# A change to a kernel

A Trainium2 kernel in Tile for eight cores. Each change is traced through the code before it is run; then its result is given, and at the end why.

## The inputs

From the reference program:

~~~python
kernel_name = 'mk_sandwich_d1_jaxref_r4_3895c6'
_drawn_inputs = setup_float32
def setup_float32(seed: int=0):
    np.random.seed(seed)
    _w = jnp.asarray
    def _L0_attn_setup():
        import jax, jax.numpy as jnp
        import numpy as np
        import math
        B, S, D = (4, 512, 256)
        H = 16
        HD = D // H
        DL = 64
        LAMBDA_DECAY = 0.01
        key = jax.random.key(0)
        ks = jax.random.split(key, 8)
        sc = lambda fan_in: 1.0 / math.sqrt(fan_in)
        return {'x': jax.random.normal(ks[0], (B, S, D), dtype=jnp.float32), 'W_q': jax.random.normal(ks[1], (D, D), dtype=jnp.float32) * sc(D), 'W_k': jax.random.normal(ks[2], (D, D), dtype=jnp.float32) * sc(D), 'W_v': jax.random.normal(ks[3], (D, D), dtype=jnp.float32) * sc(D), 'W_o': jax.random.normal(ks[4], (D, D), dtype=jnp.float32) * sc(D), 'W_down_kv': jax.random.normal(ks[5], (D, DL), dtype=jnp.float32) * sc(D), 'W_up_k': jax.random.normal(ks[6], (DL, D), dtype=jnp.float32) * sc(DL), 'W_up_v': jax.random.normal(ks[7], (DL, D), dtype=jnp.float32) * sc(DL)}
    _L0_attn_in = _L0_attn_setup()
    def _L0_ffn_setup():
        import jax, jax.numpy as jnp
        import numpy as np
        HIDDEN = 256
        N_ROUTED = 16
        N_SHARED = 2
        TOP_K = 2
        MID_R = HIDDEN // 4
        MID_S = HIDDEN // 2
        key = jax.random.key(0)
        ks = jax.random.split(key, 8)
        s = 0.02
        return {'x': jax.random.normal(ks[0], (2, 256, HIDDEN), dtype=jnp.float32), 'router_w': jax.random.normal(ks[1], (HIDDEN, N_ROUTED), dtype=jnp.float32) * s, 'wg_r': jax.random.normal(ks[2], (N_ROUTED, HIDDEN, MID_R), dtype=jnp.float32) * s, 'wu_r': jax.random.normal(ks[3], (N_ROUTED, HIDDEN, MID_R), dtype=jnp.float32) * s, 'wd_r': jax.random.normal(ks[4], (N_ROUTED, MID_R, HIDDEN), dtype=jnp.float32) * s, 'wg_s': jax.random.normal(ks[5], (N_SHARED, HIDDEN, MID_S), dtype=jnp.float32) * s, 'wu_s': jax.random.normal(ks[6], (N_SHARED, HIDDEN, MID_S), dtype=jnp.float32) * s, 'wd_s': jax.random.normal(ks[7], (N_SHARED, MID_S, HIDDEN), dtype=jnp.float32) * s}
    _L0_ffn_in = _L0_ffn_setup()
    _d = {'L0_attn_x': _L0_attn_in['x'], 'L0_attn_W_q': _L0_attn_in['W_q'], 'L0_attn_W_k': _L0_attn_in['W_k'], 'L0_attn_W_v': _L0_attn_in['W_v'], 'L0_attn_W_o': _L0_attn_in['W_o'], 'L0_attn_W_down_kv': _L0_attn_in['W_down_kv'], 'L0_attn_W_up_k': _L0_attn_in['W_up_k'], 'L0_attn_W_up_v': _L0_attn_in['W_up_v'], 'L0_ffn_router_w': _L0_ffn_in['router_w'], 'L0_ffn_wg_r': _L0_ffn_in['wg_r'], 'L0_ffn_wu_r': _L0_ffn_in['wu_r'], 'L0_ffn_wd_r': _L0_ffn_in['wd_r'], 'L0_ffn_wg_s': _L0_ffn_in['wg_s'], 'L0_ffn_wu_s': _L0_ffn_in['wu_s'], 'L0_ffn_wd_s': _L0_ffn_in['wd_s']}
    _x0 = _d['L0_attn_x']
    _d['L0_attn_x'] = jax.random.normal(jax.random.fold_in(jax.random.key(0), 1), (2, 2048, 256), dtype=_x0.dtype)
    del _x0
    return _d
def setup_float32(seed=0):
    import zlib
    import numpy as np
    out = dict(_drawn_inputs(seed))
    spreads = {}
    factors = {}
    for name, (base, spread) in spreads.items():
        noise = np.random.default_rng([zlib.crc32(name.encode()), seed]).standard_normal(out[name].shape)
        drawn = base * np.exp(spread * noise) if base else spread * noise
        out[name] = jnp.asarray(drawn.astype(out[name].dtype))
    for name, factor in factors.items():
        out[name] = (out[name] * factor).astype(out[name].dtype)
    return out
def setup_inputs():
    return {k: jnp.asarray(v).astype(jnp.bfloat16) for k, v in setup_float32(0).items()}
~~~

## The kernel

This version passes the check below.

~~~python
import math
from contextlib import ExitStack
import ml_dtypes
import numpy as np
import concourse.bass as bass
from concourse import mybir
F32 = mybir.dt.float32
BF = mybir.dt.bfloat16
U32 = mybir.dt.uint32
ALU = mybir.AluOpType
ACTF = mybir.ActivationFunctionType
AX = mybir.AxisListType
LAM = 0.01
EPS = 1e-5
def input_shard_spec():
    return {"L0_attn_x": ("core_a", None, None)}
def _tables():
    t = np.zeros((4, 128, 12), np.float32)
    lq = math.log(1.0 / 16.0)
    for c in range(4):
        for p in range(128):
            before = p % 32 < 16
            row = [-LAM, lq] if before else [LAM, -LAM * 511 + lq]
            row += [LAM, -LAM * 511] if before else [-LAM, 0.0]
            row += [math.exp(LAM * 511) if before else 0.0, 0.0 if before else math.exp(LAM * 511)]
            for r in (1, 2, 3):
                if c + r < 4:
                    row.append(0.0 if before else math.exp(-LAM * (512 * r - 511)))
                else:
                    row.append(math.exp(-LAM * (512 * (4 - r) - 511)) if before else 0.0)
            t[c, p, : len(row)] = row
    return t
def kernel(tc, ins, outs):
    nc = tc.nc
    np_bf = ml_dtypes.bfloat16
    x = ins["L0_attn_x"]
    out = outs[0]
    tab_d = nc.inline_tensor(_tables(), name="facs")
    ident_d = nc.inline_tensor(np.eye(128).astype(np_bf), name="ident_bf")
    identf_d = nc.inline_tensor(np.eye(128).astype(np.float32), name="ident_f32")
    jj, ii = np.meshgrid(np.arange(128), np.arange(128), indexing="ij")
    dm_d = nc.inline_tensor(np.exp(-2 * LAM * np.maximum(jj - ii, 0)).astype(np.float32), name="dmat")
    sel = np.zeros((16, 8, 128), np.float32)
    for m in range(8):
        sel[2 * m, m, :64] = 1
        sel[2 * m + 1, m, 64:] = 1
    sel_d = nc.inline_tensor(sel.reshape(16, 1024).astype(np_bf), name="selmat")
    with ExitStack() as es:
        wp = es.enter_context(tc.sbuf_pool(name="wp", bufs=1))
        sb = es.enter_context(tc.sbuf_pool(name="sb", bufs=2))
        pp = es.enter_context(tc.sbuf_pool(name="pp", bufs=4))
        work = [0.0]
        def mm(o, lhsT, rhs, **kw):
            k, m = lhsT.shape[0], lhsT.free_size() if hasattr(lhsT, "free_size") else int(np.prod(lhsT.shape[1:]))
            work[0] += int(np.prod(o.shape[1:])) * k / 128 * m / 128
            nc.tensor.matmul(o, lhsT=lhsT, rhs=rhs, **kw)
        def tr(o, i, idt):
            work[0] += int(np.prod(o.shape[1:])) * i.shape[0] / 128
            nc.tensor.transpose(o, i, idt)
        def W(shape, dt, name):
            return wp.tile(shape, dt, name=name)
        xs = [W([128, 4, 256], BF, f"x{r}") for r in range(4)]
        pid = nc.sync.partition_id()
        def load_x(r):
            nc.sync.dma_start(
                out=xs[r][:],
                in_=x[0, bass.ds(((pid + r) % 4) * 512, 512), :].rearrange("(a p) d -> p a d", p=128),
            )
        wk = W([128, 2, 256], BF, "wk")
        wv = W([128, 2, 256], BF, "wv")
        wq = W([128, 2, 256], BF, "wq")
        wd = W([128, 2, 64], BF, "wd")
        wuk = W([64, 256], BF, "wuk")
        wuv = W([64, 256], BF, "wuv")
        ident = W([128, 128], BF, "ident")
        identf = W([128, 128], F32, "identf")
        tab = W([128, 12], F32, "tab")
        dm = W([128, 1, 128], F32, "dm")
        load_x(0)
        nc.scalar.dma_start(out=wk[:], in_=ins["L0_attn_W_k"][:, :].rearrange("(k p) d -> p k d", p=128))
        nc.scalar.dma_start(out=wv[:], in_=ins["L0_attn_W_v"][:, :].rearrange("(k p) d -> p k d", p=128))
        nc.scalar.dma_start(out=ident[:], in_=ident_d[:, :])
        nc.sync.dma_start(
            out=tab[:], in_=tab_d[bass.ds(pid % 4, 1), :, :].rearrange("a p f -> p (a f)")
        )
        nc.scalar.dma_start(out=wd[:], in_=ins["L0_attn_W_down_kv"][:, :].rearrange("(k p) d -> p k d", p=128))
        nc.scalar.dma_start(out=wq[:], in_=ins["L0_attn_W_q"][:, :].rearrange("(k p) d -> p k d", p=128))
        nc.sync.dma_start(out=wuk[:], in_=ins["L0_attn_W_up_k"][:, :])
        nc.sync.dma_start(out=wuv[:], in_=ins["L0_attn_W_up_v"][:, :])
        load_x(1)
        nc.sync.dma_start(out=dm[:, 0, :], in_=dm_d[:, :])
        load_x(2)
        load_x(3)
        wo = W([128, 2, 256], BF, "wo")
        rw = W([128, 2, 16], BF, "rw")
        wg = W([128, 2, 1280], BF, "wg")
        wu = W([128, 2, 1280], BF, "wu")
        wdn = W([128, 10, 256], BF, "wdn")
        selt = W([16, 1024], BF, "selt")
        nc.sync.dma_start(out=identf[:], in_=identf_d[:, :])
        nc.sync.dma_start(out=wo[:], in_=ins["L0_attn_W_o"][:, :].rearrange("(k p) n -> p k n", p=128))
        nc.sync.dma_start(out=rw[:], in_=ins["L0_ffn_router_w"][:, :].rearrange("(k p) e -> p k e", p=128))
        for dst, r_, s_ in ((wg, "L0_ffn_wg_r", "L0_ffn_wg_s"), (wu, "L0_ffn_wu_r", "L0_ffn_wu_s")):
            for k in range(2):
                nc.sync.dma_start(
                    out=dst[:, k, 0:1024].rearrange("p (e m) -> p e m", m=64),
                    in_=ins[r_][:, k * 128 : (k + 1) * 128, :].rearrange("e p m -> p e m"),
                )
                nc.sync.dma_start(
                    out=dst[:, k, 1024:1280].rearrange("p (e m) -> p e m", m=128),
                    in_=ins[s_][:, k * 128 : (k + 1) * 128, :].rearrange("e p m -> p e m"),
                )
        nc.sync.dma_start(
            out=wdn[:, 0:8, :],
            in_=ins["L0_ffn_wd_r"][:, :, :].rearrange("e m d -> (e m) d").rearrange("(t p) d -> p t d", p=128),
        )
        nc.sync.dma_start(out=wdn[:, 8:10, :], in_=ins["L0_ffn_wd_s"][:, :, :].rearrange("n p d -> p n d"))
        nc.sync.dma_start(out=selt[:], in_=sel_d[:, :])
        es.enter_context(
            tc.manual_schedule(
                engines={
                    mybir.EngineType.PE,
                    mybir.EngineType.Activation,
                    mybir.EngineType.DVE,
                    mybir.EngineType.Pool,
                }
            )
        )
        zero = W([128, 128], BF, "zero")
        nc.gpsimd.memset(zero[:], 0.0)
        mhalf = W([128, 4], F32, "mhalf")
        nc.vector.memset(mhalf[:], -0.5)
        warm = W([128, 4], F32, "warm")
        io512 = W([128, 512], F32, "io512")
        nc.gpsimd.iota(io512[:], pattern=[[1, 512]], base=0, channel_multiplier=0, allow_small_or_imprecise_dtypes=True)
        io16 = io512[:, 0:16]
        facq = W([128, 512], F32, "facq")
        fack = W([128, 512], F32, "fack")
        vs = W([128, 16, 16, 32], BF, "vs")
        qs = W([128, 4, 512], BF, "qs")
        kp = W([128, 4, 512], BF, "kp")
        km = W([128, 4, 512], BF, "km")
        ko = W([128, 4, 3, 512], BF, "ko")
        def banks(pool):
            def get(dt=F32):
                return pool.tile([128, 512 if dt == F32 else 1024], dt, name="w", tag="w")[:]
            return get
        def dup(ap):
            p = ap.shape[0]
            n = ap.shape[1] // 16
            return ap.rearrange("p (h d) -> p h d", d=16).unsqueeze(2).to_broadcast([p, n, 2, 16])
        def stats(blocks, name):
            n = len(blocks)
            st = sb.tile([128, n, 6], F32, name=name + "st", tag=f"st{n}", bufs=4)
            mv = sb.tile([128, n, 2], F32, name=name + "mv", tag=f"mv{n}", bufs=8)
            for i in range(n):
                nc.vector.bn_stats(st[:, i, :], blocks[i])
            for i in range(n):
                nc.vector.bn_aggr(mv[:, i, :], st[:, i, :])
            ve = sb.tile([128, n], F32, name=name + "ve", tag=f"ve{n}", bufs=4)
            nc.vector.tensor_scalar(ve[:], mv[:, :, 1], EPS, None, op0=ALU.add)
            rs = sb.tile([128, n], F32, name=name + "rs", tag=f"rs{n}", bufs=8)
            nc.gpsimd.tensor_tensor(rs[:], ve[:], mhalf[:, 0:n], op=ALU.pow)
            return mv, rs
        xns = [W([128, 4, 256], BF, f"xn{r}") for r in range(4)]
        xnT = [W([128, 2, 512], BF, f"xnT{r}") for r in range(4)]
        xst = {}
        def x_stats(r, half):
            xst[r, half] = stats([xs[r][:, 2 * half + i, :] for i in range(2)], "x")
        def x_norm(r, a, eng):
            mv, rs = xst[r, a // 2]
            i = a % 2
            eng.tensor_scalar(
                xns[r][:, a, :], xs[r][:, a, :], mv[:, i, 0:1], rs[:, i : i + 1], op0=ALU.subtract, op1=ALU.mult
            )
        def x_trans(r, half, bk, copy):
            p = bk(BF)
            for k in range(2):
                for i in range(2):
                    a = 2 * half + i
                    tr(
                        p[:, k * 256 + i * 128 : k * 256 + i * 128 + 128], xns[r][:, a, k * 128 : (k + 1) * 128], ident[:]
                    )
            copy(
                xnT[r][:, :, half * 256 : half * 256 + 256],
                p[:, 0:512].rearrange("p (k n) -> p k n", k=2),
            )
        wck = W([128, 2, 512], BF, "wck")
        wcv = W([128, 2, 256], BF, "wcv")
        wqd = W([128, 2, 512], BF, "wqd")
        def proj(p, w, r, g, c0, c1):
            for k in range(2):
                mm(
                    p[:, 0 : c1 - c0],
                    lhsT=w[:, k, g * 128 : (g + 1) * 128],
                    rhs=xnT[r][:, k, c0:c1],
                    start=k == 0,
                    stop=k == 1,
                )
        def k_out(dst, p, c0, c1, col):
            nc.vector.scalar_tensor_tensor(
                dst, p, tab[:, col : col + 1], fack[:, c0:c1], op0=ALU.mult, op1=ALU.mult
            )
        def prep_k0(g, bk):
            p = bk()
            proj(p, wck, 0, g, 0, 512)
            k_out(kp[:, g, 0:256], p[:, 0:256], 0, 256, 4)
            k_out(km[:, g, 128:512], p[:, 128:512], 128, 512, 5)
        def prep_k0_rest(g, bk):
            p = bk()
            proj(p, wck, 0, g, 256, 512)
            k_out(kp[:, g, 256:512], p[:, 0:256], 256, 512, 4)
        def prep_k(r, g, bk):
            p = bk()
            proj(p, wck, r, g, 0, 512)
            k_out(ko[:, g, r - 1, :], p, 0, 512, 5 + r)
        def prep_q(g0, half, bk):
            p = bk()
            c = slice(half * 256, half * 256 + 256)
            for g in range(2):
                proj(p[:, g * 256 : (g + 1) * 256], wqd, 0, g0 + g, c.start, c.stop)
            nc.vector.tensor_tensor(
                qs[:, g0 : g0 + 2, c],
                p.rearrange("p (g n) -> p g n", g=2),
                facq[:, c].unsqueeze(1).to_broadcast([128, 2, 256]),
                op=ALU.mult,
            )
        def prep_v(r, half, bk, copy):
            p = bk()
            for a in range(4):
                for k in range(2):
                    mm(
                        p[:, a * 128 : (a + 1) * 128],
                        lhsT=xnT[r][:, k, a * 128 : (a + 1) * 128],
                        rhs=wcv[:, k, half * 128 : half * 128 + 128],
                        start=k == 0,
                        stop=k == 1,
                    )
            copy(
                vs[:, 4 * r : 4 * r + 4, 8 * half : 8 * half + 8, 0:16],
                p.rearrange("p (a h d) -> p a h d", a=4, d=16),
            )
        units = [
            [(a, g) for g in (0, 1) for a in (0, 1)],
            [(a, g) for g in (2, 3) for a in (0, 1)],
            [(2, g) for g in range(4)],
            [(3, g) for g in range(4)],
        ]
        order = []
        for u, pairs in enumerate(units):
            if u < 2:
                order += [(a, g, r, h) for r in range(4) for a, g in pairs for h in range(4)]
            else:
                order += [(a, g, r, h) for a, g in pairs for r in range(4) for h in range(4)]
        slot = {ag: (u, i) for u, pairs in enumerate(units) for i, ag in enumerate(pairs)}
        tiles = []
        while order:
            n = 3 - len(tiles) % 2
            tiles.append(order[:n])
            order = order[n:]
        accs = {}
        def qk(ps, t, ti):
            n = 3 - ti % 2
            s = ps.tile([128, n, 512], F32, name="s", tag=f"s{n}")
            pt = pp.tile([128, n, 512], BF, name="p", tag=f"p{n}")
            for kk in range(4):
                for i, (a, g, r, h) in enumerate(t):
                    rows = slice(32 * h, 32 * h + 32)
                    cols = slice(kk * 128, kk * 128 + 128)
                    if r == 0:
                        kt = (kp if kk <= a else km)[rows, g, cols]
                    else:
                        kt = ko[rows, g, r - 1, cols]
                    mm(
                        s[:, i, cols], lhsT=kt, rhs=qs[rows, g, a * 128 : (a + 1) * 128], start=True, stop=True
                    )
            own = [i for i, (a, g, r, h) in enumerate(t) if r == 0]
            while own:
                n = sum(1 for i in own if t[i][0] == t[own[0]][0])
                a, i = t[own[0]][0], own[0]
                v = s[:, i : i + n, a * 128 : (a + 1) * 128]
                nc.vector.tensor_tensor(v, v, dm[:].to_broadcast([128, n, 128]), op=ALU.mult)
                own = own[n:]
            nc.scalar.activation(pt[:, 0 : len(t), :], s[:, 0 : len(t), :], ACTF.Exp)
            return pt
        ready = {}
        def keep_warm(acc):
            for h in range(4):
                mm(
                    acc[32 * h : 32 * h + 32, :],
                    lhsT=zero[:, 0:32],
                    rhs=wck[:, 0, :],
                    start=False,
                    stop=False,
                    skip_group_check=True,
                )
        credit = [0.0]
        def pace():
            credit[0] = min(credit[0] + work[0] - 1200, 600)
            work[0] = 0
            if credit[0] < -256 and accs and not flushed[0]:
                keep_warm(accs[max(accs)])
                credit[0] += work[0]
                work[0] = 0
            flushed[0] = False
        ready = {}
        left = {u: 16 for u in range(4)}
        flushed = [False]
        def pv(t, pt, pool):
            for i, b in enumerate(t):
                a, g, r, h = b
                ready.setdefault((a, g, r), {})[h] = pt[:, i, :]
                if len(ready[a, g, r]) < 4:
                    continue
                u, c = slot[a, g]
                if u not in accs:
                    accs[u] = pool.tile([128, 512], F32, name="acc", tag="acc")
                    mm(accs[u][:], lhsT=zero[:], rhs=wck[:, 0, :], start=True, stop=False, skip_group_check=True)
                for kk in range(4):
                    for hh, p in ready[a, g, r].items():
                        mm(
                            accs[u][32 * hh : 32 * hh + 32, c * 128 : (c + 1) * 128],
                            lhsT=vs[:, 4 * r + kk, 4 * g + hh, :],
                            rhs=p[:, kk * 128 : (kk + 1) * 128],
                            start=False,
                            stop=(r, kk) == (3, 3),
                            skip_group_check=True,
                        )
                del ready[a, g, r]
                left[u] -= 1
                if u == 3 and r == 3:
                    yield u, [(a, g)]
                elif left[u] == 0:
                    flushed[0] = True
                    yield u, units[u]
        osb = [W([128, 256], BF, f"o_{a}") for a in range(4)]
        def norm(u, pairs, bk):
            c0, n = slot[pairs[0]][1], len(pairs)
            t = sb.tile([128, 512], F32, name="u", tag="u")
            nc.vector.tensor_copy(t[:, 0 : n * 128], accs[u][:, c0 * 128 : (c0 + n) * 128])
            yield
            p = bk()
            for i in range(n):
                tr(p[:, i * 128 : (i + 1) * 128], t[:, i * 128 : (i + 1) * 128], identf[:])
            v = p[:, 0 : n * 128].rearrange("p (h d) -> p h d", d=32)
            rc = sb.tile([128, 16], F32, name="rc", tag="rc")
            nc.vector.reciprocal(rc[:, 0 : 4 * n], v[:, :, 16])
            by = {}
            for i, (a, g) in enumerate(pairs):
                by.setdefault(a, []).append((i, g))
            for a, l in by.items():
                st = l[1][0] - l[0][0] if len(l) > 1 else 1
                m = len(l)
                i0, g0 = l[0]
                vv = p.rearrange("p (c h d) -> p c h d", h=4, d=32)[:, i0 : i0 + st * (m - 1) + 1 : st, :, 0:16]
                rr = rc[:].rearrange("p (c h) -> p c h", h=4)[:, i0 : i0 + st * (m - 1) + 1 : st, :]
                nc.vector.tensor_tensor(
                    osb[a][:, g0 * 64 : (g0 + m) * 64].rearrange("p (c h d) -> p c h d", h=4, d=16),
                    vv,
                    rr.unsqueeze(3).to_broadcast([128, m, 4, 16]),
                    op=ALU.mult,
                )
            yield
        def post(a, bk, tail):
            def T(shape, dt, name):
                return W(shape, dt, f"{name}_{a}")
            p = bk(BF)
            for k in range(2):
                tr(p[:, k * 128 : (k + 1) * 128], osb[a][:, k * 128 : (k + 1) * 128], ident[:])
            oT = T([128, 2, 128], BF, "oT")
            nc.vector.tensor_copy(oT[:].rearrange("p k n -> p (k n)"), p[:, 0:256])
            yield
            y = bk()[:, 0:256]
            for k in range(2):
                mm(y, lhsT=oT[:, k, :], rhs=wo[:, k, :], start=k == 0, stop=k == 1)
            mv1, rs1 = stats([y], "y")
            yield
            x1s = T([128, 256], F32, "x1s")
            nc.vector.scalar_tensor_tensor(x1s[:], y, rs1[:, 0:1], xs[0][:, a, :], op0=ALU.mult, op1=ALU.add)
            mv, rs = stats([x1s[:]], "z")
            yield
            x2 = T([128, 256], BF, "x2")
            nc.vector.tensor_scalar(x2[:], x1s[:], mv[:, 0, 0:1], rs[:, 0:1], op0=ALU.subtract, op1=ALU.mult)
            nb = T([128, 1], F32, "nb")
            nc.vector.tensor_tensor(nb[:], mv1[:, 0, 0:1], rs1[:, 0:1], op=ALU.mult)
            yield
            p = bk(BF)
            for k in range(2):
                tr(p[:, k * 128 : (k + 1) * 128], x2[:, k * 128 : (k + 1) * 128], ident[:])
            x2T = T([128, 2, 128], BF, "x2T")
            nc.vector.tensor_copy(x2T[:].rearrange("p k n -> p (k n)"), p[:, 0:256])
            yield
            def mid(w, m, cnt):
                p = bk()
                for i in range(cnt):
                    for k in range(2):
                        mm(
                            p[:, i * 128 : (i + 1) * 128],
                            lhsT=w[:, k, (m + i) * 128 : (m + i + 1) * 128],
                            rhs=x2T[:, k, :],
                            start=k == 0,
                            stop=k == 1,
                        )
                return p[:, 0 : cnt * 128]
            def gate(m, cnt):
                gp = mid(wg, m, cnt)
                w = cnt * 128
                th = sb.tile([128, 512], F32, name="th", tag="th")
                nc.scalar.activation(th[:, 0:w], gp, ACTF.Tanh, scale=0.5)
                t1 = sb.tile([128, 512], BF, name="t1", tag="t1")
                nc.vector.scalar_tensor_tensor(t1[:, 0:w], th[:, 0:w], 1.0, gp, op0=ALU.add, op1=ALU.mult)
                return t1[:, 0:w]
            hT = T([128, 10, 128], BF, "hT")
            lp = bk()[:, 0:16]
            for k in range(2):
                mm(lp, lhsT=x2T[:, k, :], rhs=rw[:, k, :], start=k == 0, stop=k == 1)
            mx = T([128, 1], F32, "mx")
            nc.vector.reduce_max(mx[:], lp, axis=AX.X)
            e = T([128, 16], F32, "e")
            nc.vector.tensor_scalar(e[:], lp, mx[:, 0:1], None, op0=ALU.subtract)
            nc.scalar.activation(e[:], e[:], ACTF.Exp)
            t1 = gate(8, 2)
            yield
            up = mid(wu, 8, 2)
            nc.vector.scalar_tensor_tensor(
                hT[:, 8:10, :].rearrange("p a n -> p (a n)"), t1, 0.5, up, op0=ALU.mult, op1=ALU.mult
            )
            top = T([128, 8], F32, "top")
            idx = T([128, 8], U32, "idx")
            sm = T([128, 1], F32, "sm")
            den = T([128, 1], F32, "den")
            idf = T([128, 2], F32, "idf")
            wt = T([128, 2], F32, "wt")
            nc.vector.max_with_indices(top[:], idx[:], e[:])
            nc.vector.reduce_sum(sm[:], e[:], axis=AX.X)
            nc.vector.reduce_sum(den[:], top[:, 0:2], axis=AX.X)
            nc.vector.tensor_copy(idf[:], idx[:, 0:2])
            if not tail:
                yield
            nc.vector.scalar_tensor_tensor(den[:], sm[:], 1e-9, den[:], op0=ALU.mult, op1=ALU.add)
            nc.vector.reciprocal(den[:], den[:])
            nc.vector.tensor_scalar(wt[:], top[:, 0:2], den[:, 0:1], 0.5, op0=ALU.mult, op1=ALU.mult)
            cb = T([128, 2, 16], BF, "cb")
            for j in range(2):
                nc.vector.tensor_scalar(
                    cb[:, j, :], io16, idf[:, j : j + 1], wt[:, j : j + 1], op0=ALU.is_equal, op1=ALU.mult
                )
            comb = T([128, 16], BF, "comb")
            nc.vector.tensor_tensor(comb[:], cb[:, 0, :], cb[:, 1, :], op=ALU.add)
            combT = T([16, 128], BF, "combT")
            yield
            t2s = []
            for m in (0, 4):
                t1 = gate(m, 4)
                if m == 4:
                    p = bk(BF)
                    tr(p[0:16, 0:128], comb[:], ident[:])
                    nc.vector.tensor_copy(combT[:], p[0:16, 0:128])
                yield
                up = mid(wu, m, 4)
                t2 = sb.tile([128, 512], BF, name="t2", tag=f"t2{m}")
                nc.vector.tensor_tensor(t2[:], t1, up, op=ALU.mult)
                t2s.append(t2)
                yield
            for m in (0, 4):
                cp = bk()
                for i in range(4):
                    mm(
                        cp[:, i * 128 : (i + 1) * 128],
                        lhsT=selt[:, (m + i) * 128 : (m + i + 1) * 128],
                        rhs=combT[:, :],
                        start=True,
                        stop=True,
                    )
                nc.vector.tensor_tensor(
                    hT[:, m : m + 4, :].rearrange("p a n -> p (a n)"), t2s[m // 4][:], cp, op=ALU.mult
                )
                yield
            y = bk()[:, 0:256]
            for j, m in enumerate((8, 9, 0, 1, 2, 3, 4, 5, 6, 7)):
                mm(y, lhsT=hT[:, m, :], rhs=wdn[:, m, :], start=j == 0, stop=j == 9)
                if j == 5:
                    yield
            mv2, rs2 = stats([y], "y")
            yield
            t0 = T([128, 256], F32, "t0")
            nc.vector.scalar_tensor_tensor(t0[:], y, rs2[:, 0:1], x1s[:], op0=ALU.mult, op1=ALU.add)
            nc.vector.scalar_tensor_tensor(nb[:], mv2[:, 0, 0:1], rs2[:, 0:1], nb[:], op0=ALU.mult, op1=ALU.add)
            fin = T([128, 256], BF, "fin")
            nc.vector.tensor_scalar(fin[:], t0[:], nb[:, 0:1], None, op0=ALU.subtract)
            every = T([128, 8, 256], BF, "every")
            with tc.collective(replica_groups=[list(range(8))], shared_outs=[every[:]], sems=1) as cc:
                (recv,) = cc.sems
                cc.remote_dma_broadcast_einops(every[:], fin[:], remote_sem=recv, repeat="R p f -> S p R f")
                cc.wait_inc(recv, 16, acquire=[every[:]])
            o = out[:, :, :].rearrange("z s d -> (z s) d").rearrange("(r a p) d -> p r a d", r=8, p=128)
            nc.sync.dma_start(out=o[:, :, a, :], in_=every[:])
            yield
        V, S, G = nc.vector, nc.scalar, nc.gpsimd
        with tc.psum_pool(name="pw", bufs=7) as pw:
            bk = banks(pw)
            S.activation(warm[:], mhalf[:], ACTF.Exp)
            pj = bk()
            def warmup(n):
                for _ in range(n):
                    mm(
                        pj[:, 0:256], lhsT=wk[:, 0, 0:128], rhs=wv[:, 0, :], start=True, stop=True, skip_group_check=True
                    )
            def wq_dup(k):
                S.copy(wqd[:, k, :].rearrange("p (h t d) -> p h t d", t=2, d=16), dup(wq[:, k, :]))
            wkvT = W([128, 2, 256], BF, "wkvT")
            p = bk()
            for dt_ in range(2):
                for k in range(2):
                    o = p[:, dt_ * 256 + k * 128 : dt_ * 256 + (k + 1) * 128]
                    mm(o, lhsT=wk[:, k, dt_ * 128 : (dt_ + 1) * 128], rhs=ident[:], start=True, stop=False)
                    mm(o, lhsT=wv[:, k, dt_ * 128 : (dt_ + 1) * 128], rhs=ident[:], start=False, stop=True)
            S.copy(wkvT[:].rearrange("p a b -> p (a b)"), p)
            S.activation(fack[:], io512[:], ACTF.Exp, bias=tab[:, 3:4], scale=tab[:, 2:3])
            x_stats(0, 0)
            x_stats(0, 1)
            wcT = W([64, 256], BF, "wcT")
            warmup(2)
            p = bk()
            for dt_ in range(2):
                mm(p[0:64, 0:256], lhsT=wd[:, dt_, :], rhs=wkvT[:, dt_, :], start=dt_ == 0, stop=dt_ == 1)
            S.copy(wcT[:], p[0:64, 0:256])
            S.activation(facq[:], io512[:], ACTF.Exp, bias=tab[:, 1:2], scale=tab[:, 0:1])
            warmup(2)
            pw0, pw1, pwv = bk(), bk(), bk()
            mm(pw0, lhsT=wcT[:, 0:128], rhs=dup(wuk[:]), start=True, stop=True)
            mm(pw1, lhsT=wcT[:, 128:256], rhs=dup(wuk[:]), start=True, stop=True)
            S.copy(wck[:, 0, :], pw0)
            for a in range(4):
                x_norm(0, a, V)
            wq_dup(0)
            x_trans(0, 0, bk, S.copy)
            S.copy(wck[:, 1, :], pw1)
            x_trans(0, 1, bk, V.tensor_copy)
            for k in range(2):
                mm(
                    pwv[:, k * 256 : (k + 1) * 256], lhsT=wcT[:, k * 128 : (k + 1) * 128], rhs=wuv[:], start=True, stop=True
                )
            wq_dup(1)
            G.memset(vs[:, 0:4, :, 16:32], 1.0)
            x_stats(1, 0)
            prep_k0(0, bk)
            prep_q(0, 0, bk)
            for _ in range(3):
                mm(pj, lhsT=zero[:], rhs=wck[:, 0, :], start=True, stop=True, skip_group_check=True)
            x_stats(1, 1)
            S.copy(wcv[:].rearrange("p k n -> p (k n)"), pwv)
        for a in range(4):
            x_norm(1, a, G)
        G.memset(vs[:, 4:8, :, 16:32], 1.0)
        bg = []
        def at(pos, f, *args):
            bg.append((pos, lambda: f(*args)))
        def chain(*gs):
            for g_ in gs:
                yield from g_
        def one(pool, tag):
            def get(dt=F32):
                return pool.tile([128, 512 if dt == F32 else 1024], dt, name=tag, tag=tag)[:]
            return get
        gens = []
        pend = []
        def drain():
            t, pt = pend.pop(0)
            for u, pairs in pv(t, pt, ps):
                nrm = norm(u, pairs, one(ps, "m0"))
                next(nrm)
                gens.append(nrm)
                if u == 1:
                    gens[-1] = chain(nrm, post(0, one(ps, "m0"), False))
                    gens.append(post(1, one(ps, "m1"), False))
                elif u == 2:
                    gens[-1] = chain(nrm, post(2, one(ps, "m0"), False))
        def step(i):
            if len(gens) > i and next(gens[i], 1) == 1:
                gens.pop(i)
        with tc.psum_pool(name="ps", bufs=1, reuse_waits="tile") as ps:
            turn = [0]
            def bk(dt=F32):
                turn[0] ^= 1
                return one(ps, f"m{turn[0]}")(dt)
            def x_half(r, half):
                x_stats(r, half)
                for a in range(2):
                    x_norm(r, 2 * half + a, G)
                if half:
                    G.memset(vs[:, 4 * r : 4 * r + 4, :, 16:32], 1.0)
            VC = V.tensor_copy
            at(0, prep_k0, 1, bk)
            at(1, prep_v, 0, 0, bk, VC)
            for r in (1, 2, 3):
                b = 6.4 * r
                if r < 3:
                    at(b - 5, x_half, r + 1, 0)
                    at(b - 4, x_half, r + 1, 1)
                at(b - 4.4, x_trans, r, 0, bk, VC)
                at(b - 3.4, x_trans, r, 1, bk, VC)
                at(b - 2.4, prep_k, r, 0, bk)
                at(b - 1, prep_k, r, 1, bk)
                at(b + 0.2, prep_v, r, 0, bk, VC)
            at(18, prep_q, 2, 0, bk)
            at(20, prep_k0, 2, bk)
            at(22, prep_k0, 3, bk)
            at(24, prep_v, 0, 1, bk, VC)
            for r in (1, 2, 3):
                b = 25.6 + 6.4 * r
                at(b - 4.4, prep_k, r, 2, bk)
                at(b - 2.4, prep_k, r, 3, bk)
                at(b - 0.5, prep_v, r, 1, bk, VC)
            for g in range(4):
                at(42 + 2 * g, prep_k0_rest, g, bk)
            for g in range(2):
                at(43 + 2 * g, prep_q, 2 * g, 1, bk)
            bg.sort(key=lambda e: e[0])
            for ti, t in enumerate(tiles):
                pend.append((t, qk(ps, t, ti)))
                while bg and bg[0][0] <= ti:
                    bg.pop(0)[1]()
                step(0)
                if ti % 2:
                    step(1)
                if len(pend) > 2:
                    drain()
                pace()
            while pend:
                drain()
            for gen in gens:
                for _ in gen:
                    pass
        with tc.psum_pool(name="pt", bufs=7, reuse_waits="tile") as ptail:
            for _ in post(3, banks(ptail), True):
                pass
~~~

## The check

Each version is built for the chip and then run in the instruction-level simulator with its race detector on. The run must end, and the outputs must be finite and agree with the reference within bounds. A version can fail by a data race, a semaphore race, a deadlock, NaN or inf, wrong values, a read of memory that it has not written, or a refusal by the build. The simulator fills memory that was never written with NaN and refuses most reads of bytes that still belong to an earlier tile. Tile gives a tile its slot at its first write; tiles of one tag take their slots in the order in which the code first writes them, while other ready work may be reordered; a deadlock over slots is found when the kernel is built.

## Change 1, to the kernel above

~~~diff
--- before.py
+++ after.py
@@ -336,7 +336,7 @@
         osb = [W([128, 256], BF, f"o_{a}") for a in range(4)]
         def norm(u, pairs, bk):
             c0, n = slot[pairs[0]][1], len(pairs)
-            t = sb.tile([128, 512], F32, name="u", tag="u")
+            t = sb.tile([128, 512], F32, name="u", tag="u", bufs=5)
             nc.vector.tensor_copy(t[:, 0 : n * 128], accs[u][:, c0 * 128 : (c0 + n) * 128])
             yield
             p = bk()
@@ -361,35 +361,72 @@
                     op=ALU.mult,
                 )
             yield
-        def post(a, bk, tail):
+        xnb, x2Ts, es_ = {}, {}, {}
+        def front(blocks, bk):
+            def each(f):
+                return [f(a) for a in blocks]
+            def T(a, shape, dt, name):
+                return W(shape, dt, f"{name}_{a}")
+            def o_t(a):
+                p = bk(BF)
+                for k in range(2):
+                    tr(p[:, k * 128 : (k + 1) * 128], osb[a][:, k * 128 : (k + 1) * 128], ident[:])
+                oT = T(a, [128, 2, 128], BF, "oT")
+                nc.vector.tensor_copy(oT[:].rearrange("p k n -> p (k n)"), p[:, 0:256])
+                return oT
+            oTs = each(o_t)
+            yield
+            def w_o(oT):
+                y = bk()[:, 0:256]
+                for k in range(2):
+                    mm(y, lhsT=oT[:, k, :], rhs=wo[:, k, :], start=k == 0, stop=k == 1)
+                return y, stats([y], "y")
+            ys = [w_o(t) for t in oTs]
+            m1 = {a: t[1] for a, t in zip(blocks, ys)}
+            yield
+            zs = []
+            for a, (y, (mv1, rs1)) in zip(blocks, ys):
+                x1s = T(a, [128, 256], F32, "x1s")
+                nc.vector.scalar_tensor_tensor(x1s[:], y, rs1[:, 0:1], xs[0][:, a, :], op0=ALU.mult, op1=ALU.add)
+                zs.append((x1s, stats([x1s[:]], "z")))
+            del ys, y
+            yield
+            x2s = []
+            for a, (x1s, (mv, rs)) in zip(blocks, zs):
+                x2 = T(a, [128, 256], BF, "x2")
+                nc.vector.tensor_scalar(x2[:], x1s[:], mv[:, 0, 0:1], rs[:, 0:1], op0=ALU.subtract, op1=ALU.mult)
+                x2s.append(x2)
+                mvs1[a] = T(a, [128, 1], F32, "m1")
+                nc.vector.tensor_tensor(mvs1[a][:], m1[a][0][:, 0, 0:1], m1[a][1][:, 0:1], op=ALU.mult)
+                xnb[a] = x1s
+            yield
+            def x_t(a, x2):
+                p = bk(BF)
+                for k in range(2):
+                    tr(p[:, k * 128 : (k + 1) * 128], x2[:, k * 128 : (k + 1) * 128], ident[:])
+                x2T = T(a, [128, 2, 128], BF, "x2T")
+                nc.vector.tensor_copy(x2T[:].rearrange("p k n -> p (k n)"), p[:, 0:256])
+                x2Ts[a] = x2T
+            for a, x2 in zip(blocks, x2s):
+                x_t(a, x2)
+            yield
+            def logits(a):
+                lp = bk()[:, 0:16]
+                for k in range(2):
+                    mm(lp, lhsT=x2Ts[a][:, k, :], rhs=rw[:, k, :], start=k == 0, stop=k == 1)
+                mx = T(a, [128, 1], F32, "mx")
+                nc.vector.reduce_max(mx[:], lp, axis=AX.X)
+                e = T(a, [128, 16], F32, "e")
+                nc.vector.tensor_scalar(e[:], lp, mx[:, 0:1], None, op0=ALU.subtract)
+                nc.scalar.activation(e[:], e[:], ACTF.Exp)
+                es_[a] = e
+            each(logits)
+            yield
+        mvs1 = {}
+        def ffn(a, bk):
             def T(shape, dt, name):
                 return W(shape, dt, f"{name}_{a}")
-            p = bk(BF)
-            for k in range(2):
-                tr(p[:, k * 128 : (k + 1) * 128], osb[a][:, k * 128 : (k + 1) * 128], ident[:])
-            oT = T([128, 2, 128], BF, "oT")
-            nc.vector.tensor_copy(oT[:].rearrange("p k n -> p (k n)"), p[:, 0:256])
-            yield
-            y = bk()[:, 0:256]
-            for k in range(2):
-                mm(y, lhsT=oT[:, k, :], rhs=wo[:, k, :], start=k == 0, stop=k == 1)
-            mv1, rs1 = stats([y], "y")
-            yield
-            x1s = T([128, 256], F32, "x1s")
-            nc.vector.scalar_tensor_tensor(x1s[:], y, rs1[:, 0:1], xs[0][:, a, :], op0=ALU.mult, op1=ALU.add)
-            mv, rs = stats([x1s[:]], "z")
-            yield
-            x2 = T([128, 256], BF, "x2")
-            nc.vector.tensor_scalar(x2[:], x1s[:], mv[:, 0, 0:1], rs[:, 0:1], op0=ALU.subtract, op1=ALU.mult)
-            nb = T([128, 1], F32, "nb")
-            nc.vector.tensor_tensor(nb[:], mv1[:, 0, 0:1], rs1[:, 0:1], op=ALU.mult)
-            yield
-            p = bk(BF)
-            for k in range(2):
-                tr(p[:, k * 128 : (k + 1) * 128], x2[:, k * 128 : (k + 1) * 128], ident[:])
-            x2T = T([128, 2, 128], BF, "x2T")
-            nc.vector.tensor_copy(x2T[:].rearrange("p k n -> p (k n)"), p[:, 0:256])
-            yield
+            x1s, x2T, e = xnb[a], x2Ts[a], es_[a]
             def mid(w, m, cnt):
                 p = bk()
                 for i in range(cnt):
@@ -401,30 +438,21 @@
                             start=k == 0,
                             stop=k == 1,
                         )
-                return p[:, 0 : cnt * 128]
+                return p
             def gate(m, cnt):
-                gp = mid(wg, m, cnt)
-                w = cnt * 128
+                gp = mid(wg, m, cnt)[:, 0 : cnt * 128]
                 th = sb.tile([128, 512], F32, name="th", tag="th")
-                nc.scalar.activation(th[:, 0:w], gp, ACTF.Tanh, scale=0.5)
+                nc.scalar.activation(th[:, 0 : cnt * 128], gp, ACTF.Tanh, scale=0.5)
+                return gp, th
+            def silu2(gp, th):
+                w = gp.shape[1]
                 t1 = sb.tile([128, 512], BF, name="t1", tag="t1")
                 nc.vector.scalar_tensor_tensor(t1[:, 0:w], th[:, 0:w], 1.0, gp, op0=ALU.add, op1=ALU.mult)
-                return t1[:, 0:w]
+                return t1
             hT = T([128, 10, 128], BF, "hT")
-            lp = bk()[:, 0:16]
-            for k in range(2):
-                mm(lp, lhsT=x2T[:, k, :], rhs=rw[:, k, :], start=k == 0, stop=k == 1)
-            mx = T([128, 1], F32, "mx")
-            nc.vector.reduce_max(mx[:], lp, axis=AX.X)
-            e = T([128, 16], F32, "e")
-            nc.vector.tensor_scalar(e[:], lp, mx[:, 0:1], None, op0=ALU.subtract)
-            nc.scalar.activation(e[:], e[:], ACTF.Exp)
-            t1 = gate(8, 2)
-            yield
-            up = mid(wu, 8, 2)
-            nc.vector.scalar_tensor_tensor(
-                hT[:, 8:10, :].rearrange("p a n -> p (a n)"), t1, 0.5, up, op0=ALU.mult, op1=ALU.mult
-            )
+            def hv(m, cnt):
+                return hT[:, m : m + cnt, :].rearrange("p a n -> p (a n)")
+            g0 = gate(0, 4)
             top = T([128, 8], F32, "top")
             idx = T([128, 8], U32, "idx")
             sm = T([128, 1], F32, "sm")
@@ -435,34 +463,42 @@
             nc.vector.reduce_sum(sm[:], e[:], axis=AX.X)
             nc.vector.reduce_sum(den[:], top[:, 0:2], axis=AX.X)
             nc.vector.tensor_copy(idf[:], idx[:, 0:2])
-            if not tail:
-                yield
             nc.vector.scalar_tensor_tensor(den[:], sm[:], 1e-9, den[:], op0=ALU.mult, op1=ALU.add)
+            yield
+            u0 = mid(wu, 0, 4)
+            t1 = silu2(*g0)
+            yield
+            g4 = gate(4, 4)
+            del g0
+            t20 = sb.tile([128, 512], BF, name="t20", tag="t20")
+            nc.vector.tensor_tensor(t20[:], t1[:], u0, op=ALU.mult)
+            del u0
+            yield
+            u4 = mid(wu, 4, 4)
+            t1 = silu2(*g4)
             nc.vector.reciprocal(den[:], den[:])
             nc.vector.tensor_scalar(wt[:], top[:, 0:2], den[:, 0:1], 0.5, op0=ALU.mult, op1=ALU.mult)
-            cb = T([128, 2, 16], BF, "cb")
+            cb = T([128, 2, 16], F32, "cb")
             for j in range(2):
                 nc.vector.tensor_scalar(
                     cb[:, j, :], io16, idf[:, j : j + 1], wt[:, j : j + 1], op0=ALU.is_equal, op1=ALU.mult
                 )
-            comb = T([128, 16], BF, "comb")
+            comb = T([128, 16], F32, "comb")
             nc.vector.tensor_tensor(comb[:], cb[:, 0, :], cb[:, 1, :], op=ALU.add)
+            yield
+            g8 = gate(8, 2)
+            del g4
+            t24 = sb.tile([128, 512], BF, name="t24", tag="t24")
+            nc.vector.tensor_tensor(t24[:], t1[:], u4, op=ALU.mult)
+            del u4
+            yield
+            u8 = mid(wu, 8, 2)
+            tr(u8[0:16, 256:384], comb[:], identf[:])
             combT = T([16, 128], BF, "combT")
-            yield
-            t2s = []
-            for m in (0, 4):
-                t1 = gate(m, 4)
-                if m == 4:
-                    p = bk(BF)
-                    tr(p[0:16, 0:128], comb[:], ident[:])
-                    nc.vector.tensor_copy(combT[:], p[0:16, 0:128])
-                yield
-                up = mid(wu, m, 4)
-                t2 = sb.tile([128, 512], BF, name="t2", tag=f"t2{m}")
-                nc.vector.tensor_tensor(t2[:], t1, up, op=ALU.mult)
-                t2s.append(t2)
-                yield
-            for m in (0, 4):
+            nc.vector.tensor_copy(combT[:], u8[0:16, 256:384])
+            t1 = silu2(*g8)
+            yield
+            def spread(m):
                 cp = bk()
                 for i in range(4):
                     mm(
@@ -472,20 +508,30 @@
                         start=True,
                         stop=True,
                     )
-                nc.vector.tensor_tensor(
-                    hT[:, m : m + 4, :].rearrange("p a n -> p (a n)"), t2s[m // 4][:], cp, op=ALU.mult
-                )
-                yield
+                return cp
+            del g8
+            c0 = spread(0)
+            nc.vector.scalar_tensor_tensor(hv(8, 2), t1[:, 0:256], 0.5, u8[:, 0:256], op0=ALU.mult, op1=ALU.mult)
+            del u8
+            yield
+            c4 = spread(4)
+            nc.vector.tensor_tensor(hv(0, 4), t20[:], c0, op=ALU.mult)
+            del c0
+            yield
             y = bk()[:, 0:256]
-            for j, m in enumerate((8, 9, 0, 1, 2, 3, 4, 5, 6, 7)):
-                mm(y, lhsT=hT[:, m, :], rhs=wdn[:, m, :], start=j == 0, stop=j == 9)
-                if j == 5:
-                    yield
+            for j, m in enumerate((8, 9, 0, 1, 2, 3)):
+                mm(y, lhsT=hT[:, m, :], rhs=wdn[:, m, :], start=j == 0, stop=False)
+            nc.vector.tensor_tensor(hv(4, 4), t24[:], c4, op=ALU.mult)
+            del c4
+            yield
+            for m in (4, 5, 6, 7):
+                mm(y, lhsT=hT[:, m, :], rhs=wdn[:, m, :], start=False, stop=m == 7)
             mv2, rs2 = stats([y], "y")
             yield
             t0 = T([128, 256], F32, "t0")
             nc.vector.scalar_tensor_tensor(t0[:], y, rs2[:, 0:1], x1s[:], op0=ALU.mult, op1=ALU.add)
-            nc.vector.scalar_tensor_tensor(nb[:], mv2[:, 0, 0:1], rs2[:, 0:1], nb[:], op0=ALU.mult, op1=ALU.add)
+            nb = T([128, 1], F32, "nb")
+            nc.vector.scalar_tensor_tensor(nb[:], mv2[:, 0, 0:1], rs2[:, 0:1], mvs1[a][:], op0=ALU.mult, op1=ALU.add)
             fin = T([128, 256], BF, "fin")
             nc.vector.tensor_scalar(fin[:], t0[:], nb[:, 0:1], None, op0=ALU.subtract)
             every = T([128, 8, 256], BF, "every")
@@ -568,22 +614,22 @@
         def drain():
             t, pt = pend.pop(0)
             for u, pairs in pv(t, pt, ps):
-                nrm = norm(u, pairs, one(ps, "m0"))
+                nrm = norm(u, pairs, mbank)
                 next(nrm)
                 gens.append(nrm)
                 if u == 1:
-                    gens[-1] = chain(nrm, post(0, one(ps, "m0"), False))
-                    gens.append(post(1, one(ps, "m1"), False))
+                    gens.append(chain(front([0, 1], mbank), ffn(0, mbank), ffn(1, mbank)))
                 elif u == 2:
-                    gens[-1] = chain(nrm, post(2, one(ps, "m0"), False))
-        def step(i):
-            if len(gens) > i and next(gens[i], 1) == 1:
-                gens.pop(i)
+                    gens.append(chain(front([2], mbank), ffn(2, mbank)))
+        def step():
+            while gens and next(gens[0], 1) == 1:
+                gens.pop(0)
+        turn = [0]
+        def mbank(dt=F32):
+            turn[0] ^= 1
+            return one(ps, f"m{turn[0]}")(dt)
+        bk = mbank
         with tc.psum_pool(name="ps", bufs=1, reuse_waits="tile") as ps:
-            turn = [0]
-            def bk(dt=F32):
-                turn[0] ^= 1
-                return one(ps, f"m{turn[0]}")(dt)
             def x_half(r, half):
                 x_stats(r, half)
                 for a in range(2):
@@ -621,9 +667,7 @@
                 pend.append((t, qk(ps, t, ti)))
                 while bg and bg[0][0] <= ti:
                     bg.pop(0)[1]()
-                step(0)
-                if ti % 2:
-                    step(1)
+                step()
                 if len(pend) > 2:
                     drain()
                 pace()
@@ -633,5 +677,5 @@
                 for _ in gen:
                     pass
         with tc.psum_pool(name="pt", bufs=7, reuse_waits="tile") as ptail:
-            for _ in post(3, banks(ptail), True):
+            for _ in chain(front([3], banks(ptail)), ffn(3, banks(ptail))):
                 pass
~~~

### Trace

1. Hunks in order.
 - `norm`: tag `u` in `sb` goes from 2 to 5 buffers.
 - `post` splits into `front(blocks, bk)` (output projection, norms, transpose, logits) and `ffn(a, bk)`. The dicts `xnb`, `x2Ts`, `es_` and `mvs1` carry tiles between them.
 - `mid` returns the whole bank; `gate` and `silu2` are separated.
 - The order becomes routed 0-3, routed 4-7, then shared 8-9. `cb` and `comb` become F32, and the `comb` transpose goes into columns 256:384 of `u8`.
 - The final `y` group is split around a yield; `nb` is now created in `ffn`.
 - `drain` and `step` use one serial list, and banks `m0`/`m1` alternate through `mbank` for everything.
 - The tail chains `front([3])` and `ffn(3)`.

2. Names. `mvs1 = {}` comes after `def front` but before any call, so the closure finds it. `mbank` reads `ps` late, inside the `with`. In `front`, `del ys, y` removes the loop variable `y`, which exists because `blocks` is not empty; `w_o` has its own `y`. `del g0`, `u0`, `g4`, `u4`, `g8`, `u8`, `c0`, `c4` each follow the last use: `g8` is last used in `silu2(*g8)`, and `u8` in the `hv(8, 2)` line. No name is missing.

3. Can an `m0` or `m1` tile be overwritten while a later line still reads it? Each tag has one slot, so such a case can be a deadlock. Call the two banks A and B.
 - `front([0, 1])`: `p` A and `p` B, each read inside `o_t`. Then y0 A and y1 B stay held over one yield, and are read by the `x1s` lines before the next `bk`. `x_t` takes A then B, `logits` A then B, each finished in its call.
 - `ffn(0)`: g0 A; u0 B, then `silu2(*g0)` ends A. g4 A, then the `t20` product ends B. u4 B, `silu2(*g4)` ends A. g8 A, the `t24` product ends B. u8 B, `silu2(*g8)` ends A. c0 A, the `hv(8, 2)` line ends B. c4 B, the `hv(0, 4)` line ends A. y A, the `hv(4, 4)` line ends B. y is read by `stats` and `t0`.
 - That is nine calls, so `ffn(1)` starts on B with `g0`, and then takes A after `t0` was issued. The pattern repeats with letters exchanged. `front([2])` holds one y only.
 Never more than two are live, and alternation always picks the dead one.

4. Can other users of `mbank` cut in between? The background list's highest positions are 48 (`prep_k0_rest`, 42 + 2*3), 45 (`prep_q`) and 44.3 (`prep_v`). Unit 1 ends at entry 128; tiles alternate 3 and 2, so that is tile index 51, drained two trips later. The first `front` therefore starts after the last background item. Unit 0's `norm`, near trip 28, does overlap background work, but it takes and finishes `p` within one resume, and each `prep_*` finishes its bank in its call. `next(nrm)` in `drain` only copies out of `accs` and takes no `m` bank. `step()` resumes only `gens[0]`, so two chains never interleave.

5. Tag `u`. The copies are u0, u1, u2 and four for unit 3, seven in all. The unit 1 chain needs roughly 2 + 6 + 22 resumes from trip 54, thus to about 84. Unit 2's copy comes near 79 and waits; unit 3's come near 86, 92, 98 and in the final drain. At worst u2 and four u3 copies wait together: five. The sixth and seventh need u0 and u1, whose norms are long issued. With two buffers this would have stalled; five close it.

6. Other rotating tags. `th` (2 buffers) is read one step after its write. `t1` (2) is consumed before its second successor: the g0 one by the `t20` line, the g4 one by `t24`, the g8 one by `hv(8, 2)`. `t20` and `t24` have one live tile each. `mv1`/`rs1` have 8: for two blocks y0, y1, z0, z1 make four, and `m1` is last read in the `x2` stage.

7. Is `osb[a]` complete before `front` reads it? `gens` order is norm u0, norm u1, then `front([0, 1])`; units 0 and 1 cover g 0..3 of a = 0, 1. Norm u2 precedes `front([2])`. Unit 3's norms are all exhausted by `for gen in gens` before the tail. On `step`, a yielded None differs from 1, so only exhausted generators are popped. No chain is lost.

8. The `u8` bank. `mid(wu, 8, 2)` writes columns 0:256 and both of its groups close with `stop=k == 1`. Then `tr(u8[0:16, 256:384], comb[:], identf[:])` writes 16 partitions by 128 columns: fp32 input, fp32 identity, fp32 PSUM. Does it hurt the `up` values? The Trainium skill on PSUM says a `first_mm` write clears bits and not data, and nothing accumulates into 0:256 afterwards. The vector copy reads exactly `u8[0:16, 256:384]`, and `combT` stays BF beside the BF `selt`. F32 `comb` rounds once at that copy, closer to exact than before.

9. Reads of unwritten columns: `silu2` for g8 has w = 256 and the reader takes `t1[:, 0:256]`. `u0` and `u4` are full banks, since four 128-column pieces are written. `c0` and `c4` are filled by `spread`. `combT` is written before `c0`. `hv(8, 2)` is issued before `y`'s first group, `hv(0, 4)` as well, and `hv(4, 4)` before the matmuls for m 4..7. The group runs start on m = 8 and stop on m = 7, with no other start in that bank.

10. Arithmetic. Routed: (tanh+1)*g*u times `wt`, which carries 0.5. Shared: 0.5 is in the `hv(8, 2)` line. `den` is computed before a yield and its reciprocal after, on the same engine through tracked tiles. `nb` = mean2*rs2 + `mvs1`, the same sum as before.

11. `pace` sees different work, so `keep_warm` may fire elsewhere. After a unit's flush it could write the old `accs[max(accs)]` before the next accumulator exists; it adds zero times `wck`, with `start=False`, to a bank already copied and not yet reassigned. Harmless; for unit 3 it adds zero too.

12. Space. `u` grows by 3 * 2048 = 6144 bytes. Rough total: constants and weights 38.8 KB, attention buffers 66 KB, four blocks 46 KB, `sb` 23 KB, `pp` 20.5 KB, about 195,000 bytes against the roughly 208 KiB (212,992) in the Trainium skill on SBUF. PSUM stays 3+2+1+1+1 = 8 banks; the tail uses 7.

13. Weighing. Nothing found fails. The riskiest access is y0/y1 held over a yield with only two banks; it is closed by the serial `step` on `gens[0]` and by background work ending at position 48. Next is the waiting `u` copies, closed by `bufs=5`. Forecast: a pass, with a slot-cycle deadlock the leading residual risk.

Verdict before the run: it passes the check (chance of passing: 88 in 100).

### Result

The version passed the check.

## Why change 1 passed

A near version deadlocked:

~~~text
concourse.bass_interp.DeadlockException: Deadlock detected!
Tile u_3459 (needed by I-3460, InstTensorCopy from kernel.py::340) is waiting for a slot of tag 'u' (without tag= or offset=, a tile's tag is its name) of pool 'sb' (bufs=2); all of that tag's slots are held by u_3004, u_3252.
If the tiles on a line above must be live at the same time, raise bufs= for their tag or give some of them another tag.
Core 0, ins I-3482, InstBNStats from kernel.py::157 deadlocked waiting for instruction I-3460, InstTensorCopy from kernel.py::340 to start in instruction I-3482
[cut]
~~~

From that version to this one:

~~~diff
--- before.py
+++ after.py
@@ -337,5 +337,5 @@
         def norm(u, pairs, bk):
             c0, n = slot[pairs[0]][1], len(pairs)
-            t = sb.tile([128, 512], F32, name="u", tag="u")
+            t = sb.tile([128, 512], F32, name="u", tag="u", bufs=5)
             nc.vector.tensor_copy(t[:, 0 : n * 128], accs[u][:, c0 * 128 : (c0 + n) * 128])
             yield
~~~

The tightest place is tag `u`. `norm` writes its copy of the accumulator at `next(nrm)` in `drain`, but its transposes are issued only when `step`, or at the end `for gen in gens`, reaches that generator. The change makes `step` serial on `gens[0]`.

By hand count, unit 2's copy is issued at trip 78 and read at trip 82, once `ffn(1, mbank)` has ended. The chain of `front([2], mbank)` and `ffn(2, mbank)` then holds the head through trip 99. Unit 3's first three copies are issued at trips 84, 91 and 97, all before any of their transposes. Three slots are therefore needed.

With `bufs=2` the message shows exactly this: `u_3459` needs a slot, and `u_3004` and `u_3252` hold both. Likely these are unit 3's third, first and second copies. `manual_schedule` lists DVE, which keeps its instructions in the order written, so I-3482, a BNStats, waits behind the copy I-3460. It is likely the `stats([y], "y")` of `ffn(2)`, issued at trip 98. The transposes that would free a slot come later still.

`bufs=5` prevents this. The rule comes from the message: tiles of a tag live at the same time need that many slots. Banks `m0` and `m1` hold because at most two tiles are live and the serial `step` keeps chains from interleaving.

The trace in hindsight. The forecast was right. Step 5 decided it: it found the waiting `u` copies and closed them with `bufs=5`.

Its peak is false: "At worst u2 and four u3 copies wait together: five". u2 is read at trip 82, and unit 3's first three at trips 100, 101 and 102, before the last copy; the peak is three. Its trips "near 86, 92, 98" are 84, 91 and 97, and the unit 1 chain's last yield is at trip 81, where it has "about 84".

Step 4's "Unit 1 ends at entry 128; tiles alternate 3 and 2, so that is tile index 51" is false: the last entry is 127, in tile 50, drained at trip 52.

Step 8's "closer to exact than before" is false. The two top indices differ, so each sum in `comb` adds a zero. The BF `cb` already rounded each weight once, and the old BF sum and transpose added no further rounding. `combT` holds the same rounded weights either way.

The pass settles the bank alternation and the space, and the `u8` transpose in the simulator; the chip is not run.

To carry over. When side work is made serial behind one generator, count for each tag written before its generator waits in the list how many tiles are written before the first is read, and compare that with `bufs`.
